# A change to a kernel

A Trainium2 kernel in raw Bass. Each change is traced through the code before it is run; then its result is given, and at the end why.

## The inputs

From the reference program:

~~~python
kernel_name = 'mk_flamingo_gated_d1_seqx_r4_ca9f71'
~~~

The reference program's inputs, by name, type and shape:

~~~text
x: float32 [4, 512, 256]
ctx_512: float32 [4, 1601, 128]
g_xattn: float32 [1]
g_ffn: float32 [1]
L0_xattn_Wk: float32 [256, 256]
L0_xattn_bk: float32 [256]
L0_xattn_Wq: float32 [256, 256]
L0_xattn_bq: float32 [256]
L0_xattn_Wv: float32 [256, 256]
L0_xattn_bv: float32 [256]
L0_xattn_Wck: float32 [128, 256]
L0_xattn_bck: float32 [256]
L0_xattn_Wcq: float32 [256, 256]
L0_xattn_bcq: float32 [256]
L0_xattn_Wcv: float32 [128, 256]
L0_xattn_bcv: float32 [256]
L0_xattn_Wp: float32 [256, 256]
L0_xattn_bp: float32 [256]
L0_ffn_sg: float32 [704, 256]
L0_ffn_su: float32 [704, 256]
L0_ffn_sd: float32 [256, 704]
L0_ffn_rg: float32 [7, 704, 256]
L0_ffn_ru: float32 [7, 704, 256]
L0_ffn_rd: float32 [7, 256, 704]
L0_ffn_wr: float32 [7, 256]
L0_ffn_rb: float32 [7]
~~~

## The kernel

This version passes the check below. Parts that the changes do not touch are left out, as marked.

~~~python
from contextlib import ExitStack
import numpy as np
import concourse.bass as bass
from concourse import mybir
F32 = mybir.dt.float32
BF16 = mybir.dt.bfloat16
U32 = mybir.dt.uint32
ACT = mybir.ActivationFunctionType
ALU = mybir.AluOpType
AX_X = mybir.AxisListType.X
P = 128
B, T, C = 4, 512, 256
TC, CC = 1601, 128
H, D = 16, 16
NB = 4
NU = B * H
TT = T // P
NT = B * TT
CT = -(-TC // P)
CTAIL = TC - (CT - 1) * P
VT = TT + CT
NE, I = 7, 704
TOP = 2
E8 = NE + 1
CH = I // 2
CUTS = [(c * CH + i, min(P, CH - i)) for c in range(2) for i in range(0, CH, P)]
IT = len(CUTS)
WE = 4 * I + IT * C
NTOK = B * T
NSLOT = (NTOK * TOP + NE * (P - 1)) // P
SHARED = NE
ROUTE_WIDTHS = [P, P, P, NT, E8 * E8, NSLOT, NSLOT + 1, TOP * NT, 1]
ROUTE_COLS = sum(ROUTE_WIDTHS)
ROUTE_AT = [(sum(ROUTE_WIDTHS[:i]), sum(ROUTE_WIDTHS[:i + 1])) for i in range(len(ROUTE_WIDTHS))]
SCALE = float(D) ** -0.5
EPS = 1e-5
LOW = -1e30
KROWS = 6 * D
MROWS = 2
VW = 32
CHUNK = 512
NCH = TC // CHUNK
TAIL = TC - NCH * CHUNK
MAX_PIECES = [("cross", qt, j) for qt in range(TT) for j in range(NCH)] + [("tail",), ("pair",), ("self", 2), ("self", 3)]
NMAX = len(MAX_PIECES)
X, Y = True, False
GROUPS = [[(X, 0, 0), (X, 1, 512)], [(X, 2, 0), (Y, 0, 512)], [(Y, 1, 0), (Y, 3, 384), (Y, 2, 512)],
          [(X, 3, 0), (X, 4, 512)], [(X, 5, 0), (X, 6, 512)], [(X, 7, 0), (X, 8, 512)],
          [(X, 9, 0), (X, 10, 512)], [(X, 11, 0), (X, 12, 512)]]
BUFFER = [0, 1, 2, 3, 4, 1, 5, 3]
BUF_AT = [0, 1024, 2048, 2816, 3840, 4864]
BUF_END = 5888
NG = len(GROUPS)
BATCHES = [[(X, 0), (X, 1), (X, 2), (Y, 0)], [(X, 3), (X, 4), (X, 5), (Y, 1)],
           [(X, 6), (X, 7), (X, 8), (Y, 2), (Y, 3)], [(X, 9), (X, 10), (X, 11), (X, 12)]]
AFTER = [1, 4, 5, 7]
NPV = 2 * len(BATCHES)
FREED = [-6, -2, -2, 0, -2, 2, 0, 4]
WHERE = {(c, kt): BUF_AT[BUFFER[g]] + c0 for g, grp in enumerate(GROUPS) for c, kt, c0 in grp}
NR = 3
CPAD = CT * P
HALF = NMAX // 2
def schedule():
    out = []
    for g in range(NG):
        tiles = [("score", g, i) for i in range(len(GROUPS[g]))]
        out += tiles[:1] + [("max", 2 * g)] + tiles[1:] + [("values", g - 3)]
        if g == 4:
            out.append(("norm",))
        if g == 6:
            out.append(("rows",))
        out.append(("max", 2 * g + 1))
    return out
OUTPUTS_AT = 11
def run_steps(eng, step):
    step(0, 0, False, True, True)
    step(1, 1, True, True, True)
    turns = (NU - 2 - 2) // NR
    with eng.Fori(0, turns) as i:
        for r in range(NR):
            step(i * NR + (r + 2), (r + 2) % NR, True, True, True)
    for u in range(NR * turns + 2, NU):
        step(u, u % NR, True, u + 1 < NU, u + 2 < NU)
TURN_AT = [16, 10, 10, 10]
PREP_CHUNKS = [(0, 401), (401, 801), (801, 1201), (1201, 1601)]
def width(cross, kt):
    return T if cross else T - kt * P
PE_ORDER = schedule()
def program(nc, a):
    ctx = ExitStack()
    with ctx:
        def sb(name, shape, dt=F32):
            return ctx.enter_context(nc.sbuf_tensor(name, shape, dt))
        def sem(name):
            return ctx.enter_context(nc.semaphore(name))
        q_parts = nc.dram_tensor("q_parts", (NU, D, 3, 2 * T), BF16, kind="Internal").ap()
        k_parts = nc.dram_tensor("k_parts", (NU, D, 3, T + TC), BF16, kind="Internal").ap()
        xn_rows = nc.dram_tensor("xn_rows", (NTOK, C), F32, kind="Internal").ap()
        y_rows = nc.dram_tensor("y_rows", (TOP * NTOK + P, C), F32, kind="Internal").ap()
        ps = ctx.enter_context(nc.psum_tensor("ps", [P, 7, 512], F32))
        ps7 = ctx.enter_context(nc.psum_tensor("ps7", [P, 512], F32))
        x = sb("x", [P, NT, C])
        xnT = sb("xnT", [P, 2, B * T])
        shared = sb("shared", [P, NT * C])
        xn = shared[:, :].rearrange("p (t c) -> p t c", t=NT)
# ... lines 106 to 112 left out
        def region(part):
            return arena[:, place[part][0]:place[part][1]]
# ... lines 115 to 152 left out
        router = sb("router", [P, 4 * NT * E8])
# ... lines 154 to 161 left out
        weight = sb("weight", [P, TOP, NT])
        tile_expert = sb("tile_expert", [P, NSLOT], U32)
        slot_table = sb("slot_table", [P, NSLOT, 2], U32)
        rt_end = [(NE - 1) * WE]
        def rt(*shape):
            n = int(np.prod(shape))
            o = rt_end[0]
            rt_end[0] += n
            assert rt_end[0] <= NE * WE
            v = arena[:, o:o + n]
            if len(shape) == 2:
                v = v.rearrange("p (a b) -> p a b", a=shape[0])
            if len(shape) == 3:
                v = v.rearrange("p (a b c) -> p a b c", a=shape[0], b=shape[1])
            return v
        rconst = rt(ROUTE_COLS)
        before, ones, slot_of, bounds, below, tile_no, tile_begin, result_row, spare_row = [
            rconst[:, c0:c1] for c0, c1 in ROUTE_AT]
        counts = rt(NT + 1, E8)
        passed = rt(E8, NT)
        ntiles = rt(E8)
        earlier = rt(E8, E8)
        start = rt(E8)
        reached = rt(NSLOT, NE - 1)
        expert_no = rt(NSLOT)
        at = rt(NT, E8)
        taken = rt(NT, E8)
        slot = rt(TOP, NT)
        slot_tile = rt(TOP, NT)
        lane = rt(TOP, NT)
        from_tile = rt(NT, NSLOT + 1)
        row_in = rt(NT, NSLOT)
        in_lane = rt(2, 4, P)
        table = rt(NSLOT)
        empty = rt(NSLOT)
        result_at = rt(NSLOT)
        back = rt(NSLOT)
# ... lines 199 to 205 left out
        yt = bv
        xgT = work[:, 0:4 * P].rearrange("p (b k t) -> p b k t", b=2, k=2)
        gate_s = work[:, 4 * P:4 * P + I].rearrange("p (c i) -> p c i", c=2)
        hid = work[:, 4 * P + I:4 * P + 2 * I].rearrange("p (c i) -> p c i", c=2)
        hidT = work[:, 4 * P + 2 * I:4 * P + 2 * I + IT * P].rearrange("p (i t) -> p i t", i=IT)
        results = [xnT[:, :, :].rearrange("p k (t c) -> p (k t) c", c=C), xn]
        names = ("loaded early x_loaded setup_done ln_done std_ready sqrt_done prep_mm prep_freed hi_done mid_done "
                 "split_done scr0 scr1 scr2 scr3 stack0 stack1 stack2 v_ready qk_done exp_done pv_done max_mm max_red "
                 "m_all m_hi m_split rows_tr rows_ready o_evac norm_mm sums_in rsum_ready y_parts y_done  dve_chain "
                 "pool_chain tail_mm tail_freed x2_ready tanh_done bias_gated x_biased logits_mm gap_ready exp2_done "
                 "rows_out took_ready counts_mm counts_out lane_ready table_mm table_out "
                 "shared_load routed_load route_load up_mm silu_done h_done down_mm acc_done gathered0 gathered1 turned xT_ready "
                 "up2_mm silu2_done h2_done h_turned hT_ready down2_mm y_ready scattered back0 back1 back2 back3 first_in stored routed").split()
        S = {n: sem(n) for n in names}
        scr = [S[f"scr{i}"] for i in range(NB)]
        stack = [S[f"stack{i}"] for i in range(NR)]
        gathered = [S["gathered0"], S["gathered1"]]
        back_in = [S[f"back{b}"] for b in range(B)]
        block = ctx.enter_context(nc.Block())
        early_loads = [
            (wck, a["Wck"]), (wcv, a["Wcv"]), (bqk[:, :, :], a["bqk"]), (bv[:, :, :], a["bvp"]),
            (ctxT[:, 0:TC], a["ctxT"][:, 0:TC]),
        ]
        EARLY = 16 * len(early_loads)
# ... lines 230 to 240 left out
        LOADED = 16 * len(weight_loads)
        def mixed(some, others):
            return [p for _, p in sorted([((i + 0.5) / len(l), p) for l in (some, others) for i, p in enumerate(l)])]
# ... lines 244 to 255 left out
        NSPLIT = len(split_of)
        FIRST = NSPLIT // B
        turn_end = {b: 1 + max(n for n, p in enumerate(pieces) if p[:2] == ("turn", b)) for b in range(B)}
        def scratch(b, t, hf, c0, c1):
            dst, at = ((q_parts, 0), (q_parts, T), (k_parts, 0), (k_parts, T))[t]
            u0 = b * H + hf * (H // 2)
            return dst[u0:u0 + H // 2, :, :, at + c0:at + c1].rearrange("u d i c -> (u d) i c")
        def place_of(t):
            return (0, 1, 2) if t < 2 else (2, 1, 0)
        @block.sync
        def _(sp):
# ... lines 267 to 271 left out
            RUNS = ((0, 48), (48, 80), (80, 96))
            def stack_load(u, r, run, q):
                d0, d1 = RUNS[run]
                n = (d1 - d0) // D
                if q:
                    dst = qst[d0:d1, r, :, :].rearrange("p i t -> p (i t)")
                    src = q_parts[bass.ds(u, 1), :, 0:n, :]
                else:
                    dst = kst[d0:d1, r, 0:T + TC]
                    src = k_parts[bass.ds(u, 1), :, 3 - n:3, :]
                sp.dma_start(dst, src.rearrange("a d i t -> (a i) d t")).then_inc(stack[r], 16)
            def stack_loads(u, r):
                for run in range(3):
                    stack_load(u, r, run, True)
                    stack_load(u, r, run, False)
            first_loads = [(r, r, run, q) for r in range(NR) for run in range(3) for q in (True, False)]
            for n, p in enumerate(pieces):
# ... lines 289 to 293 left out
                if i == 0:
                    for k in range(NB):
                        sp.wait_ge(scr[k], 16 * len(range(k, FIRST, NB)))
                    sp.wait_ge(S["pool_chain"], 6)
                if 0 <= i < len(first_loads):
                    stack_load(*first_loads[i])
                sp.wait_ge(S["split_done"], s + 1)
                sp.dma_start(scratch(b, t, hf, c0, c1), cut[:, s % NB, :, 0:c1 - c0]).then_inc(scr[s % NB], 16)
            for i in range(NB):
                sp.wait_ge(scr[i], 16 * len(range(i, NSPLIT, NB)))
            with sp.Fori(0, NU // NR - 1) as i:
                for r in range(NR):
                    sp.wait_ge(S["qk_done"], i * (NR * NG) + NG * (r + 1))
                    stack_loads(i * NR + (NR + r), r)
            sp.wait_ge(S["qk_done"], (NU - NR) * NG)
            stack_loads(NU - 1, (NU - 1) % NR)
            sp.wait_ge(S["pv_done"], NU * NPV)
            sp.dma_start(weights[:, SHARED, :], a["experts"][SHARED]).then_inc(S["shared_load"], 16)
            sp.dma_start(rconst, a["route"]).then_inc(S["route_load"], 16)
            for e in range(NE - 1):
                sp.dma_start(weights[:, e, :], a["experts"][e]).then_inc(S["routed_load"], 16)
            for b in range(B):
                sp.wait_ge(S["ln_done"], NT + TT * (b + 1))
                sp.dma_start(xn_rows[b * T:(b + 1) * T].rearrange("(t p) c -> p t c", p=P),
                             xn[:, b * TT:(b + 1) * TT, :]).then_inc(S["rows_out"], 16)
            sp.wait_ge(S["routed"], 1)
            sp.dma_start(weights[:, NE - 1, :], a["experts"][NE - 1]).then_inc(S["routed_load"], 16)
            sp.wait_ge(S["scattered"], 16 * NSLOT)
            for b in range(B):
                for k in range(TOP):
                    r0 = k * NTOK + b * T
                    sp.dma_start(results[k][:, b * TT:(b + 1) * TT, :],
                                 y_rows[r0:r0 + T].rearrange("(t p) c -> p t c", p=P)).then_inc(back_in[b], 16)
            for b in range(B):
                sp.wait_ge(S["x2_ready"], NT + TT * (b + 1))
                sp.dma_start(a["out"].rearrange("(t p) c -> p t c", p=P)[:, b * TT:(b + 1) * TT, :],
                             x[:, b * TT:(b + 1) * TT, :]).then_inc(S["stored"], 16)
            sp.wait_ge(S["stored"], 16 * B)
        @block.tensor
        def _(pe):
            def layer_turn(bank, b, k):
                for t in range(TT):
                    mm = pe.transpose(bank[:, t * P:(t + 1) * P], xn[:, b * TT + t, k * P:(k + 1) * P], ident[:, :])
                return mm
# ... lines 338 to 429 left out
            def max_rows(v):
                pe.wait_ge(S["m_split"], v + 1)
                for i in range(2):
                    for t in range(TT):
                        r = 64 + 32 * i
                        mm = pe.matmul(ps7[r:r + MROWS, t * P:(t + 1) * P], mparts[:, i, t, :], identb[:, :],
                                       start=True, stop=True)
                mm.then_inc(S["rows_tr"], 1)
# ... lines 438 to 471 left out
            def norm(u):
                for t in range(TT):
                    mm = pe.transpose(ps7[:, t * P:(t + 1) * P], osb[:, t * P:(t + 1) * P], ident[:, :])
                mm.then_inc(S["norm_mm"], 1)
# ... lines 476 to 491 left out
            def logits(b):
                pe.wait_ge(S["tail_freed"], 8 + 2 * b + 2)
                for t in range(b * TT, (b + 1) * TT):
                    for k in range(2):
                        mm = pe.matmul(ps7[:, t * E8:t * E8 + NE], xnT[:, k, t * P:(t + 1) * P], wr[:, k, :],
                                       start=(k == 0), stop=(k == 1))
                mm.then_inc(S["logits_mm"], 1)
# ... lines 499 to 523 left out
            def shared_up(tb):
                for it, (i0, m) in enumerate(CUTS):
                    k0 = tb * IT + it
                    if k0 >= 2:
                        pe.wait_ge(S["h_done"], k0 - 1)
                    for j, w in enumerate((wgs, wus)):
                        for k in range(2):
                            mm = pe.matmul(ps[0:m, 2 * (k0 % 2) + j, :], w[:, k, i0:i0 + m],
                                           xnT[:, k, tb * T:(tb + 1) * T], start=(k == 0), stop=(k == 1))
                    mm.then_inc(S["up_mm"], 1)
            def shared_down(tb):
                if tb:
                    pe.wait_ge(S["acc_done"], tb)
                pe.wait_ge(S["h_done"], (tb + 1) * IT)
                for t in range(TT):
                    out = ps[:, 4 + t // 2, (t % 2) * C:(t % 2 + 1) * C]
                    for it, (i0, m) in enumerate(CUTS):
                        mm = pe.matmul(out, hT[tb % 2][0:m, it, t * P:(t + 1) * P], wds[0:m, it, :],
                                       start=(it == 0), stop=(it == IT - 1))
                mm.then_inc(S["down_mm"], 1)
            def count_tokens():
                pe.wait_ge(S["took_ready"], 1)
                flat = took.rearrange("p t e -> p (t e)")
                out = ps[:, 6, :]
                pe.matmul(out[:, 0:NT * E8], before, flat, start=True, stop=False, skip_group_check=True)
                for j in range(1, NT):
                    pe.matmul(out[:, j * E8:NT * E8], ones, flat[:, 0:(NT - j) * E8], start=False, stop=(j == NT - 1),
                              skip_group_check=True)
                for t in range(NT):
                    mm = pe.matmul(out[:, NT * E8:(NT + 1) * E8], ones, took[:, t, :], start=(t == 0), stop=(t == NT - 1),
                                   skip_group_check=True)
                mm.then_inc(S["counts_mm"], 1)
            def fill_table(c):
                for n in range(4 * c, 4 * c + 4):
                    pe.wait_ge(S["lane_ready"], n + 1)
                    for j in range(4):
                        mm = pe.matmul(ps7[:, 0:NSLOT], in_lane[:, n % 2, j, :], row_in[:, 4 * (n % 4) + j, :],
                                       start=(n + j == 0), stop=(n == 7 and j == 3), skip_group_check=True)
                    mm.then_inc(S["table_mm"], 1)
            def turn_rows(i, b, bank=5):
                pe.wait_ge(gathered[b], (i - b) * 8 + 16)
                for k in range(2):
                    mm = pe.transpose(ps[:, bank, k * P:(k + 1) * P], xg[:, b, k * P:(k + 1) * P], ident[:, :])
                mm.then_inc(S["turned"], 1)
            def up(i, b, e):
                pe.wait_ge(S["xT_ready"], i + 1)
                for c in range(2):
                    for j in range(2):
                        for k in range(2):
                            o = (2 * j + k) * I + c * CH
                            mm = pe.matmul(ps[:, 2 * c + j, 0:CH], xgT[:, b, k, :], weights[:, bass.ds(e, 1), o:o + CH],
                                           start=(k == 0), stop=(k == 1))
                    mm.then_inc(S["up2_mm"], 1)
            def down(i, e):
                pe.wait_ge(S["hT_ready"], i * 2 + 2)
                if not (isinstance(i, int) and i == 0):
                    pe.wait_ge(S["y_ready"], i)
                for it, (i0, m) in enumerate(CUTS):
                    o = 4 * I + it * C
                    mm = pe.matmul(ps[:, 4, 0:C], hidT[0:m, it, :], weights[0:m, bass.ds(e, 1), o:o + C],
                                   start=(it == 0), stop=(it == IT - 1))
                mm.then_inc(S["down2_mm"], 1)
            def turn_hidden(i):
                for c in range(2):
                    pe.wait_ge(S["h2_done"], i * 2 + (c + 1))
                    bank = ps[:, 6, :] if c == 0 else ps7
                    for n, (i0, m) in enumerate(CUTS[3 * c:3 * c + 3]):
                        mm = pe.transpose(bank[0:m, n * P:(n + 1) * P], hid[:, c, i0 - c * CH:i0 - c * CH + m], ident[:, :])
                    mm.then_inc(S["h_turned"], 1)
            def expert_of(i):
                return pe.value_load(tile_expert[0:1, bass.ds(i, 1)], min_val=0, max_val=NE - 1)
            def turn(i, b, last):
                up(i, b, expert_of(i))
                down(i - 1, expert_of(i - 1))
                if not last:
                    turn_rows(i + 1, 1 - b)
                turn_hidden(i)
# ... lines 601 to 625 left out
        def _(act):
            act.wait_ge(S["std_ready"], 1)
            act.activation(sd[:, :], sd[:, :], ACT.Sqrt).then_inc(S["sqrt_done"], 1)
            def first_part(n):
                _, b, t, hf, c0, c1 = pieces[n]
                s = split_of[n]
                act.wait_ge(S["prep_mm"], n + 1)
                if s >= NB:
                    act.wait_ge(scr[s % NB], 16 * (s // NB))
                act.activation(cut[:, s % NB, place_of(t)[0], 0:c1 - c0], ps[:, n % 7, 0:c1 - c0], ACT.Identity,
                               bias=bqk[:, t, hf:hf + 1]).then_inc(S["hi_done"], 1)
            def second_part(n):
                _, b, t, hf, c0, c1 = pieces[n]
                s = split_of[n]
                act.wait_ge(S["prep_freed"], n + 1)
                act.activation(cut[:, s % NB, place_of(t)[1], 0:c1 - c0], res[:, s % NB, 0:c1 - c0], ACT.Copy
                               ).then_inc(S["mid_done"], 1)
# ... lines 643 to 651 left out
            def rows(v, r):
                act.wait_ge(S["rows_tr"], v + 1)
                for i in range(2):
                    p0 = 64 + 32 * i
                    act.activation(qst[KROWS:KROWS + MROWS, r, i, :], ps7[p0:p0 + MROWS, :], ACT.Copy
                                   ).then_inc(S["rows_ready"], 1)
            def sums_out(u):
                act.wait_ge(S["pv_done"], u * NPV)
                act.activation(osb[:, :], ps[:, 6, :], ACT.Copy).then_inc(S["o_evac"], 1)
# ... lines 661 to 679 left out
            for n in range(8):
                b, k = divmod(n, 2)
                act.wait_ge(S["tail_mm"], n + 1)
                act.activation(xnT[:, k, b * T:(b + 1) * T], ps[:, n % 4, :], ACT.Copy).then_inc(S["tail_freed"], 1)
            act.wait_ge(S["std_ready"], 2)
            act.activation(sd[:, :], sd[:, :], ACT.Sqrt).then_inc(S["sqrt_done"], 1)
            for n in range(8):
                b, k = divmod(n, 2)
                act.wait_ge(S["tail_mm"], 9 + NT + n)
                act.activation(xnT[:, k, b * T:(b + 1) * T], ps[:, n % 4, :], ACT.Copy).then_inc(S["tail_freed"], 1)
            act.wait_ge(S["gap_ready"], 1)
            act.activation(e2[:, :], e2[:, :], ACT.Exp).then_inc(S["exp2_done"], 1)
            def shared_silu(tb):
                for it, (i0, m) in enumerate(CUTS):
                    k0 = tb * IT + it
                    act.wait_ge(S["up_mm"], k0 + 1)
                    if k0 >= 2:
                        act.wait_ge(S["h_done"], k0 - 1)
                    else:
                        act.wait_ge(S["rows_out"], 16 * B)
                    act.activation(sg[0:m, k0 % 2, :], ps[0:m, 2 * (k0 % 2), :], ACT.Silu).then_inc(S["silu_done"], 1)
            shared_silu(0)
            act.wait_ge(S["counts_mm"], 1)
            act.activation(counts.rearrange("p t e -> p (t e)"), ps[:, 6, 0:(NT + 1) * E8], ACT.Copy).then_inc(S["counts_out"], 1)
            shared_silu(1)
            shared_silu(2)
            act.wait_ge(S["table_mm"], 8)
            act.activation(table, ps7[:, 0:NSLOT], ACT.Copy).then_inc(S["table_out"], 1)
            shared_silu(3)
            def turn(i):
                for c in range(2):
                    act.wait_ge(S["up2_mm"], i * 2 + (c + 1))
                    act.activation(gate_s[:, c, :], ps[:, 2 * c, 0:CH], ACT.Silu).then_inc(S["silu2_done"], 1)
                for c in range(2):
                    act.wait_ge(S["h_turned"], i * 2 + (c + 1))
                    bank = ps[:, 6, :] if c == 0 else ps7
                    m = CUTS[2][1]
                    act.activation(hidT[:, 3 * c:3 * c + 2, :].rearrange("p i t -> p (i t)"), bank[:, 0:2 * P], ACT.Copy)
                    act.activation(hidT[0:m, 3 * c + 2, :], bank[0:m, 2 * P:3 * P], ACT.Copy).then_inc(S["hT_ready"], 1)
            turn(0)
            with act.Fori(1, NSLOT) as i:
                turn(i)
        @block.gpsimd
        def _(pool):
# ... lines 724 to 735 left out
            for n, p in enumerate(pieces):
# ... lines 737 to 744 left out
                pool.tensor_tensor(cut[:, s % NB, place_of(t)[2], 0:w], res[:, s % NB, 0:w],
                                   cut[:, s % NB, place_of(t)[1], 0:w], ALU.subtract).then_inc(S["split_done"], 1)
            def value_copy(v, r):
                src = v_all[:, bass.ds(v, 1), :, :]
                pool.tensor_copy(vst[:, r:r + 1, :, 0:D], src).then_inc(S["v_ready"], 1)
            def head_output(u):
                v = u - 1
                dst = xn[:, bass.ds(v // H * TT, TT), bass.ds(v % H * D, D)]
                pool.wait_ge(S["y_parts"], u)
                pool.tensor_tensor(dst, yb[:, 0, :, :], yb[:, 1, :, :], ALU.add).then_inc(S["y_done"], 1)
            def step(u, r, prev, nxt, nxt2):
                if nxt:
                    if prev:
                        pool.wait_ge(S["pv_done"], u * NPV)
                    value_copy(u + 1, (r + 1) % NR)
                    pool.wait_ge(S["v_ready"], u + 2)
                if prev:
                    head_output(u)
                    pool.wait_ge(S["y_done"], u)
# ... lines 764 to 767 left out
            for t in range(NT):
                pool.tensor_tensor(x[:, t, :], x[:, t, :], bv[:, 2, :], ALU.add).then_inc(S["x_biased"], 1)
                pool.wait_ge(S["x_biased"], t + 1)
            run_steps(pool, step)
            head_output(NU)
            def gather(i):
                if i >= 2:
                    pool.wait_ge(S["turned"], i - 1)
                pool.indirect_dma_start(out=xg[:, i % 2, :], out_offset=None, in_=xn_rows,
                                        in_offset=bass.IndirectOffsetOnAxis(slot_table[:, i, 0:1], 0)
                                        ).then_inc(gathered[i % 2], 16)
            def scatter(i):
                if i:
                    pool.wait_ge(S["scattered"], i * 16)
                pool.wait_ge(S["y_ready"], i + 1)
                pool.indirect_dma_start(out=y_rows, out_offset=bass.IndirectOffsetOnAxis(slot_table[:, i, 1:2], 0),
                                        in_=yt[:, i % 2, :], in_offset=None).then_inc(S["scattered"], 16)
            pool.wait_ge(S["rows_out"], 16 * B)
            pool.wait_ge(S["routed"], 1)
            gather(0)
            gather(1)
# ... lines 789 to 793 left out
        def _(dve):
            chain = [0]
            def link(ins):
                chain[0] += 1
                ins.then_inc(S["dve_chain"], 1)
                dve.wait_ge(S["dve_chain"], chain[0])
            def normalise(k):
                for t in range(NT - 1):
                    dve.bn_aggr(mv[:, t, :], st[:, t, :])
                link(dve.bn_aggr(mv[:, NT - 1, :], st[:, NT - 1, :]))
                dve.tensor_scalar(sd[:, :], mv[:, :, 1], EPS, None, ALU.add).then_inc(S["std_ready"], 1)
                dve.wait_ge(S["sqrt_done"], k)
                link(dve.reciprocal(rs[:, :], sd[:, :]))
                for t in range(NT):
                    dve.tensor_scalar(xn[:, t, :], x[:, t, :], mv[:, t, 0:1], rs[:, t:t + 1],
                                      ALU.subtract, ALU.mult).then_inc(S["ln_done"], 1)
            dve.wait_ge(S["x_loaded"], 16)
            for t in range(NT - 1):
# ... lines 812 to 820 left out
            dve.wait_ge(S["tanh_done"], 1)
            dve.tensor_scalar(bv[:, 2, :], bv[:, 2, :], tg[:, 0:1], None, ALU.mult).then_inc(S["bias_gated"], 1)
            for n, p in enumerate(pieces):
                bk = ps[:, n % 7, :]
# ... lines 825 to 861 left out
            def max_parts(v, i):
                if i == 0:
                    dve.wait_ge(S["max_red"], v * NMAX + NMAX)
                    dve.tensor_reduce(mneg[:, 1, :], mx[:, :, :], AX_X, ALU.max).then_inc(S["m_all"], 1)
                if i == 1:
                    dve.wait_ge(S["m_all"], v + 1)
                    dve.tensor_scalar(mparts[:, :, :, 0], mneg[:, :, :], -1.0, None, ALU.mult).then_inc(S["m_hi"], 1)
                if i == 2:
                    dve.wait_ge(S["m_hi"], v + 1)
                    dve.scalar_tensor_tensor(out=mparts[:, :, :, 1], in0=mneg[:, :, :], scalar=-1.0,
                                             in1=mparts[:, :, :, 0], op0=ALU.mult, op1=ALU.subtract
                                             ).then_inc(S["m_split"], 1)
# ... lines 874 to 892 left out
            def step(u, r, prev, nxt, nxt2):
                for c in range(NMAX):
                    if c < HALF and nxt:
                        reduce_piece(u + 1, c + HALF)
                    elif c >= HALF and nxt2:
                        reduce_piece(u + 2, c - HALF)
                    if nxt and HALF - 1 <= c < HALF + 2:
                        max_parts(u + 1, c - HALF + 1)
                    if prev and OUTPUTS_AT <= c < OUTPUTS_AT + 3:
                        outputs(u, c - OUTPUTS_AT)
# ... lines 903 to 913 left out
            for t in range(NT):
                dve.wait_ge(S["tail_mm"], 9 + t)
                dve.scalar_tensor_tensor(out=x[:, t, :], in0=ps[:, 4 + t % 3, 0:C], scalar=tg[:, 0:1], in1=x[:, t, :],
                                         op0=ALU.mult, op1=ALU.add).then_inc(S["x2_ready"], 1)
                if t:
                    dve.wait_ge(S["x2_ready"], t)
                    dve.bn_stats(st[:, t - 1, :], x[:, t - 1, :])
            dve.wait_ge(S["x2_ready"], NT)
            link(dve.bn_stats(st[:, NT - 1, :], x[:, NT - 1, :]))
            normalise(2)
# ... lines 924 to 927 left out
            def first_largest(src, m, s):
                full = [P, NT, E8]
                link(dve.tensor_reduce(m[:, :], src[:, :, :], AX_X, ALU.max))
                link(dve.tensor_tensor(s[:, :, :], src[:, :, :], m[:, :].unsqueeze(2).to_broadcast(full), ALU.is_equal))
                link(dve.tensor_tensor(key[:, :, :], s[:, :, :], desc[:, :].unsqueeze(1).to_broadcast(full), ALU.mult))
                link(dve.tensor_reduce(km[:, :], key[:, :, :], AX_X, ALU.max))
                link(dve.tensor_tensor(s[:, :, :], key[:, :, :], km[:, :].unsqueeze(2).to_broadcast(full), ALU.is_equal))
# ... lines 935 to 937 left out
            first_largest(lg, m2, s2)
            dve.tensor_tensor(took, s1, s2, ALU.add).then_inc(S["took_ready"], 1)
            dve.tensor_tensor(e2[:, :], m2[:, :], m1[:, :], ALU.subtract).then_inc(S["gap_ready"], 1)
            dve.wait_ge(S["exp2_done"], 1)
            link(dve.tensor_scalar(rd[:, :], e2[:, :], 1.0, None, ALU.add))
            link(dve.reciprocal(rd[:, :], rd[:, :]))
            link(dve.tensor_scalar(weight[:, 0, :], rd[:, :], tg[:, 1:2], None, ALU.mult))
            link(dve.tensor_tensor(weight[:, 1, :], weight[:, 0, :], e2[:, :], ALU.mult))
            def shared_hidden(tb):
                if tb == 1:
                    dve.wait_ge(S["rows_out"], 16 * B)
                if tb >= 2:
                    dve.wait_ge(S["down_mm"], tb - 1)
                for it, (i0, m) in enumerate(CUTS):
                    k0 = tb * IT + it
                    dve.wait_ge(S["silu_done"], k0 + 1)
                    dve.tensor_tensor(hT[tb % 2][0:m, it, :], sg[0:m, k0 % 2, :], ps[0:m, 2 * (k0 % 2) + 1, :],
                                      ALU.mult).then_inc(S["h_done"], 1)
            def shared_out(tb):
                dve.wait_ge(S["down_mm"], tb + 1)
                for t in range(TT):
                    n = tb * TT + t
                    ins = dve.scalar_tensor_tensor(out=x[:, n, :], in0=ps[:, 4 + t // 2, (t % 2) * C:(t % 2 + 1) * C],
                                                   scalar=tg[:, 1:2], in1=x[:, n, :], op0=ALU.mult, op1=ALU.add)
                ins.then_inc(S["acc_done"], 1)
            def first_slots():
                dve.wait_ge(S["counts_out"], 1)
# ... lines 965 to 982 left out
            def table_parts(k):
# ... lines 984 to 988 left out
                                              op0=ALU.mult, op1=ALU.add))
                if k:
                    dve.wait_ge(S["table_mm"], 4)
                link(dve.tensor_tensor(row_in, from_tile[:, :, 0:NSLOT], from_tile[:, :, 1:NSLOT + 1], ALU.subtract))
                link(dve.tensor_tensor(row_in, row_in, result_row[:, k * NT:(k + 1) * NT].unsqueeze(2).to_broadcast(
                    [P, NT, NSLOT]), ALU.mult))
                full = [P, 4, P]
                for n in range(4):
                    g = 4 * k + n
# ... lines 998 to 1002 left out
            def finish_table():
                dve.wait_ge(S["table_out"], 1)
                link(dve.tensor_scalar(empty, table, 0.0, spare_row, ALU.is_equal, ALU.mult))
                link(dve.scalar_tensor_tensor(out=result_at, in0=table, scalar=-1.0, in1=empty, op0=ALU.add, op1=ALU.add))
                link(dve.tensor_copy(slot_table[:, :, 1], result_at))
                for k in range(TOP):
                    link(dve.tensor_scalar(back, result_at, float((k + 1) * NTOK), -float(NTOK), ALU.is_ge, ALU.mult))
                    link(dve.tensor_tensor(empty, result_at if k == 0 else empty, back, ALU.add))
                dve.tensor_copy(slot_table[:, :, 0], empty).then_inc(S["routed"], 1)
            def rows_turned(i, b, bank=5):
                dve.wait_ge(S["turned"], i + 1)
                dve.tensor_copy(xgT[:, b, :, :].rearrange("p k t -> p (k t)"), ps[:, bank, 0:2 * P]).then_inc(S["xT_ready"], 1)
            def hidden(i):
                for c in range(2):
                    dve.wait_ge(S["silu2_done"], i * 2 + (c + 1))
                    dve.tensor_tensor(hid[:, c, :], gate_s[:, c, :], ps[:, 2 * c + 1, 0:CH], ALU.mult).then_inc(S["h2_done"], 1)
            def result(i, b, first):
                if not first:
                    dve.wait_ge(S["scattered"], i * 16 - 16)
                dve.wait_ge(S["down2_mm"], i + 1)
                dve.tensor_copy(yt[:, b, :], ps[:, 4, 0:C]).then_inc(S["y_ready"], 1)
            def turn(i, b, first):
                hidden(i)
                result(i - 1, 1 - b, first)
                rows_turned(i + 1, 1 - b)
# ... lines 1028 to 1047 left out
            hidden(NSLOT - 1)
            result(NSLOT - 2, 0, False)
            result(NSLOT - 1, 1, False)
            dve.wait_ge(S["acc_done"], B)
            for b in range(B):
                dve.wait_ge(back_in[b], 32)
                for k in range(TOP):
                    for t in range(b * TT, (b + 1) * TT):
                        if k:
                            dve.wait_ge(S["first_in"], t + 1)
                        dve.scalar_tensor_tensor(out=x[:, t, :], in0=results[k][:, t, :], scalar=weight[:, k, t:t + 1],
                                                 in1=x[:, t, :], op0=ALU.mult, op1=ALU.add
                                                 ).then_inc(S["x2_ready" if k else "first_in"], 1)
def kernel(**inputs):
    import numpy as np
    import concourse.bacc as bacc
    from concourse.bass_utils import run_bass_kernel_spmd
    i = {k.replace("L0_xattn_", "").replace("L0_ffn_", ""): np.asarray(v) for k, v in inputs.items()}
    def over(v, n):
        return np.broadcast_to(v.reshape(1, n), (P, n))
    future = np.triu(np.full((P, P), LOW, np.float32), 1)
    masks = np.concatenate([np.zeros((P, P), np.float32), future, np.full((P, P), LOW, np.float32), future.T], axis=1)
    lane = np.arange(P).reshape(P, 1)
    rows = np.arange(TOP * NT).reshape(1, TOP * NT) * P
    route = np.concatenate([np.triu(np.ones((P, P)), 1), np.ones((P, P)), over(np.arange(P), P), over(np.arange(NT) * P, NT),
                            over(np.tril(np.ones((E8, E8)), -1), E8 * E8), over(np.arange(NSLOT), NSLOT),
                            over(np.arange(NSLOT + 1) * P, NSLOT + 1), rows + lane + 1, TOP * NTOK + lane + 1],
                           axis=1).astype(np.float32)
    def expert_weights(g, u, d):
        dn = np.zeros((P, IT, C), np.float32)
        for it, (i0, m) in enumerate(CUTS):
            dn[:m, it] = d.T[i0:i0 + m]
        up = [w.T.reshape(2, P, I).transpose(1, 0, 2).reshape(P, 2 * I) for w in (g, u)]
        return np.concatenate(up + [dn.reshape(P, IT * C)], axis=1)
    experts = [expert_weights(i["rg"][e], i["ru"][e], i["rd"][e]) for e in range(NE)]
    experts.append(expert_weights(i["sg"], i["su"], i["sd"]))
    arrays = {
        "x": i["x"].reshape(B * T, C),
        "ctxT": i["ctx_512"].transpose(2, 0, 1).reshape(CC, B * TC),
        "Wq": i["Wq"], "Wcq": i["Wcq"], "Wk": i["Wk"], "Wck": i["Wck"], "Wv": i["Wv"], "Wcv": i["Wcv"], "Wp": i["Wp"],
        "bqk": np.stack([i[n].reshape(2, P).T for n in ("bq", "bcq", "bk", "bck")], axis=1),
        "bvp": np.stack([over(i[n], C) for n in ("bv", "bcv", "bp")], axis=1),
        "gates": np.concatenate([over(i["g_xattn"], 1), over(i["g_ffn"], 1)], axis=1),
        "wrT": i["wr"].T,
        "rb": np.concatenate([over(i["rb"], NE), np.zeros((P, 1), np.float32)], axis=1),
        "experts": np.stack(experts), "route": route,
        "ident": np.eye(P, dtype=np.float32), "masks": masks,
        "desc": over(np.arange(E8, 0, -1).astype(np.float32), E8),
    }
    arrays = {k: np.ascontiguousarray(v) for k, v in arrays.items()}
    nc = bacc.Bacc("TRN2", target_bir_lowering=False, num_devices=1)
    aps = {k: nc.dram_tensor("in_" + k, v.shape, F32, kind="ExternalInput").ap() for k, v in arrays.items()}
    aps["out"] = nc.dram_tensor("out", (B * T, C), F32, kind="ExternalOutput").ap()
    program(nc, aps)
    r = run_bass_kernel_spmd(nc, [{"in_" + k: v for k, v in arrays.items()}], core_ids=[0])
    return r.results[0]["out"].reshape(B, T, C)
~~~

## The check

Each version is built for the chip and then run in the instruction-level simulator with its race detector on. The run must end, and the outputs must be finite and agree with the reference within bounds. A version can fail by a data race, a semaphore race, a deadlock, NaN or inf, wrong values, a read of memory that it has not written, or a refusal by the build. The simulator fills memory that was never written with NaN and refuses most reads of bytes that still belong to an earlier tile. The race detector takes semaphore waits and drains, with what follows from them, as order. Queue order serves between TensorE's matmuls and transposes, except in the row-tile case below; on another engine it does not order a compute instruction's write after an earlier compute instruction's read, whatever the distance. It also counts as data races, when nothing orders them, two engines on one PSUM bank and 32-partition quadrant, reads included; two matmuls from different row tiles of one tiling mode into one bank and quadrant; and two Pool instructions in which different Q7 cores both read or both write the same 16 partitions, the cores being counted from each operand's start partition. A wait on an engine's compute instruction covers its earlier compute instructions. Most reads of SBUF or PSUM bytes last written under another tensor's name are refused, padding included.

## Change 1, to the kernel above

~~~diff
--- before.py
+++ after.py
@@ -29,7 +29,7 @@
 NTOK = B * T
 NSLOT = (NTOK * TOP + NE * (P - 1)) // P
 SHARED = NE
-ROUTE_WIDTHS = [P, P, P, NT, E8 * E8, NSLOT, NSLOT + 1, TOP * NT, 1]
+ROUTE_WIDTHS = [P, P, P, NT, E8 * E8, NSLOT, NSLOT + 1, NT, 1]
 ROUTE_COLS = sum(ROUTE_WIDTHS)
 ROUTE_AT = [(sum(ROUTE_WIDTHS[:i]), sum(ROUTE_WIDTHS[:i + 1])) for i in range(len(ROUTE_WIDTHS))]
 SCALE = float(D) ** -0.5
@@ -96,7 +96,6 @@
         q_parts = nc.dram_tensor("q_parts", (NU, D, 3, 2 * T), BF16, kind="Internal").ap()
         k_parts = nc.dram_tensor("k_parts", (NU, D, 3, T + TC), BF16, kind="Internal").ap()
         xn_rows = nc.dram_tensor("xn_rows", (NTOK, C), F32, kind="Internal").ap()
-        y_rows = nc.dram_tensor("y_rows", (TOP * NTOK + P, C), F32, kind="Internal").ap()
         ps = ctx.enter_context(nc.psum_tensor("ps", [P, 7, 512], F32))
         ps7 = ctx.enter_context(nc.psum_tensor("ps7", [P, 512], F32))
         x = sb("x", [P, NT, C])
@@ -162,6 +161,7 @@
         weight = sb("weight", [P, TOP, NT])
         tile_expert = sb("tile_expert", [P, NSLOT], U32)
         slot_table = sb("slot_table", [P, NSLOT, 2], U32)
+        slot_weight = router[:, 0:NSLOT]
         rt_end = [(NE - 1) * WE]
         def rt(*shape):
             n = int(np.prod(shape))
@@ -175,14 +175,12 @@
                 v = v.rearrange("p (a b c) -> p a b c", a=shape[0], b=shape[1])
             return v
         rconst = rt(ROUTE_COLS)
-        before, ones, slot_of, bounds, below, tile_no, tile_begin, result_row, spare_row = [
+        before, ones, slot_of, bounds, below, tile_no, tile_begin, token_no, spare_row = [
             rconst[:, c0:c1] for c0, c1 in ROUTE_AT]
         counts = rt(NT + 1, E8)
-        passed = rt(E8, NT)
         ntiles = rt(E8)
         earlier = rt(E8, E8)
         start = rt(E8)
-        reached = rt(NSLOT, NE - 1)
         expert_no = rt(NSLOT)
         at = rt(NT, E8)
         taken = rt(NT, E8)
@@ -190,8 +188,11 @@
         slot_tile = rt(TOP, NT)
         lane = rt(TOP, NT)
         from_tile = rt(NT, NSLOT + 1)
-        row_in = rt(NT, NSLOT)
+        row_in = rt(NT, 2 * NSLOT)
         in_lane = rt(2, 4, P)
+        lanes = in_lane.rearrange("p a b c -> p (a b c)")
+        passed = lanes[:, 0:E8 * NT].rearrange("p (e t) -> p e t", e=E8)
+        reached = lanes[:, E8 * NT:E8 * NT + NSLOT * (NE - 1)].rearrange("p (i e) -> p i e", i=NSLOT)
         table = rt(NSLOT)
         empty = rt(NSLOT)
         result_at = rt(NSLOT)
@@ -208,19 +209,17 @@
         gate_s = work[:, 4 * P:4 * P + I].rearrange("p (c i) -> p c i", c=2)
         hid = work[:, 4 * P + I:4 * P + 2 * I].rearrange("p (c i) -> p c i", c=2)
         hidT = work[:, 4 * P + 2 * I:4 * P + 2 * I + IT * P].rearrange("p (i t) -> p i t", i=IT)
-        results = [xnT[:, :, :].rearrange("p k (t c) -> p (k t) c", c=C), xn]
         names = ("loaded early x_loaded setup_done ln_done std_ready sqrt_done prep_mm prep_freed hi_done mid_done "
                  "split_done scr0 scr1 scr2 scr3 stack0 stack1 stack2 v_ready qk_done exp_done pv_done max_mm max_red "
                  "m_all m_hi m_split rows_tr rows_ready o_evac norm_mm sums_in rsum_ready y_parts y_done  dve_chain "
                  "pool_chain tail_mm tail_freed x2_ready tanh_done bias_gated x_biased logits_mm gap_ready exp2_done "
                  "rows_out took_ready counts_mm counts_out lane_ready table_mm table_out "
                  "shared_load routed_load route_load up_mm silu_done h_done down_mm acc_done gathered0 gathered1 turned xT_ready "
-                 "up2_mm silu2_done h2_done h_turned hT_ready down2_mm y_ready scattered back0 back1 back2 back3 first_in stored routed").split()
+                 "up2_mm silu2_done h2_done h_turned hT_ready down2_mm y_ready scattered based routed").split()
         S = {n: sem(n) for n in names}
         scr = [S[f"scr{i}"] for i in range(NB)]
         stack = [S[f"stack{i}"] for i in range(NR)]
         gathered = [S["gathered0"], S["gathered1"]]
-        back_in = [S[f"back{b}"] for b in range(B)]
         block = ctx.enter_context(nc.Block())
         early_loads = [
             (wck, a["Wck"]), (wcv, a["Wcv"]), (bqk[:, :, :], a["bqk"]), (bv[:, :, :], a["bvp"]),
@@ -316,19 +315,15 @@
                 sp.wait_ge(S["ln_done"], NT + TT * (b + 1))
                 sp.dma_start(xn_rows[b * T:(b + 1) * T].rearrange("(t p) c -> p t c", p=P),
                              xn[:, b * TT:(b + 1) * TT, :]).then_inc(S["rows_out"], 16)
+            sp.dma_start(a["out"][NTOK:NTOK + P], xn[:, NT - 1, :]).then_inc(S["based"], 16)
             sp.wait_ge(S["routed"], 1)
             sp.dma_start(weights[:, NE - 1, :], a["experts"][NE - 1]).then_inc(S["routed_load"], 16)
+            for b in range(B):
+                sp.wait_ge(S["acc_done"], b + 1)
+                sp.dma_start(a["out"][b * T:(b + 1) * T].rearrange("(t p) c -> p t c", p=P),
+                             x[:, b * TT:(b + 1) * TT, :]).then_inc(S["based"], 16)
+            sp.wait_ge(S["based"], 16 * (B + 1))
             sp.wait_ge(S["scattered"], 16 * NSLOT)
-            for b in range(B):
-                for k in range(TOP):
-                    r0 = k * NTOK + b * T
-                    sp.dma_start(results[k][:, b * TT:(b + 1) * TT, :],
-                                 y_rows[r0:r0 + T].rearrange("(t p) c -> p t c", p=P)).then_inc(back_in[b], 16)
-            for b in range(B):
-                sp.wait_ge(S["x2_ready"], NT + TT * (b + 1))
-                sp.dma_start(a["out"].rearrange("(t p) c -> p t c", p=P)[:, b * TT:(b + 1) * TT, :],
-                             x[:, b * TT:(b + 1) * TT, :]).then_inc(S["stored"], 16)
-            sp.wait_ge(S["stored"], 16 * B)
         @block.tensor
         def _(pe):
             def layer_turn(bank, b, k):
@@ -557,7 +552,7 @@
                 for n in range(4 * c, 4 * c + 4):
                     pe.wait_ge(S["lane_ready"], n + 1)
                     for j in range(4):
-                        mm = pe.matmul(ps7[:, 0:NSLOT], in_lane[:, n % 2, j, :], row_in[:, 4 * (n % 4) + j, :],
+                        mm = pe.matmul(ps7[:, 0:2 * NSLOT], in_lane[:, n % 2, j, :], row_in[:, 4 * (n % 4) + j, :],
                                        start=(n + j == 0), stop=(n == 7 and j == 3), skip_group_check=True)
                     mm.then_inc(S["table_mm"], 1)
             def turn_rows(i, b, bank=5):
@@ -704,7 +699,8 @@
             shared_silu(1)
             shared_silu(2)
             act.wait_ge(S["table_mm"], 8)
-            act.activation(table, ps7[:, 0:NSLOT], ACT.Copy).then_inc(S["table_out"], 1)
+            act.activation(table, ps7[:, 0:NSLOT], ACT.Copy)
+            act.activation(slot_weight[:, :], ps7[:, NSLOT:2 * NSLOT], ACT.Copy).then_inc(S["table_out"], 1)
             shared_silu(3)
             def turn(i):
                 for c in range(2):
@@ -779,9 +775,11 @@
             def scatter(i):
                 if i:
                     pool.wait_ge(S["scattered"], i * 16)
+                else:
+                    pool.wait_ge(S["based"], 16 * (B + 1))
                 pool.wait_ge(S["y_ready"], i + 1)
-                pool.indirect_dma_start(out=y_rows, out_offset=bass.IndirectOffsetOnAxis(slot_table[:, i, 1:2], 0),
-                                        in_=yt[:, i % 2, :], in_offset=None).then_inc(S["scattered"], 16)
+                pool.indirect_dma_start(out=a["out"], out_offset=bass.IndirectOffsetOnAxis(slot_table[:, i, 1:2], 0),
+                                        in_=yt[:, i % 2, :], in_offset=None, compute_op=ALU.add).then_inc(S["scattered"], 16)
             pool.wait_ge(S["rows_out"], 16 * B)
             pool.wait_ge(S["routed"], 1)
             gather(0)
@@ -989,9 +987,13 @@
                                               op0=ALU.mult, op1=ALU.add))
                 if k:
                     dve.wait_ge(S["table_mm"], 4)
-                link(dve.tensor_tensor(row_in, from_tile[:, :, 0:NSLOT], from_tile[:, :, 1:NSLOT + 1], ALU.subtract))
-                link(dve.tensor_tensor(row_in, row_in, result_row[:, k * NT:(k + 1) * NT].unsqueeze(2).to_broadcast(
-                    [P, NT, NSLOT]), ALU.mult))
+                full = [P, NT, NSLOT]
+                link(dve.tensor_tensor(row_in[:, :, NSLOT:2 * NSLOT], from_tile[:, :, 0:NSLOT], from_tile[:, :, 1:NSLOT + 1],
+                                       ALU.subtract))
+                link(dve.tensor_tensor(row_in[:, :, 0:NSLOT], row_in[:, :, NSLOT:2 * NSLOT],
+                                       token_no.unsqueeze(2).to_broadcast(full), ALU.mult))
+                link(dve.tensor_tensor(row_in[:, :, NSLOT:2 * NSLOT], row_in[:, :, NSLOT:2 * NSLOT],
+                                       weight[:, k, :].unsqueeze(2).to_broadcast(full), ALU.mult))
                 full = [P, 4, P]
                 for n in range(4):
                     g = 4 * k + n
@@ -1005,10 +1007,9 @@
                 link(dve.tensor_scalar(empty, table, 0.0, spare_row, ALU.is_equal, ALU.mult))
                 link(dve.scalar_tensor_tensor(out=result_at, in0=table, scalar=-1.0, in1=empty, op0=ALU.add, op1=ALU.add))
                 link(dve.tensor_copy(slot_table[:, :, 1], result_at))
-                for k in range(TOP):
-                    link(dve.tensor_scalar(back, result_at, float((k + 1) * NTOK), -float(NTOK), ALU.is_ge, ALU.mult))
-                    link(dve.tensor_tensor(empty, result_at if k == 0 else empty, back, ALU.add))
-                dve.tensor_copy(slot_table[:, :, 0], empty).then_inc(S["routed"], 1)
+                link(dve.tensor_scalar(back, result_at, float(NTOK), -float(NTOK), ALU.is_ge, ALU.mult))
+                link(dve.tensor_tensor(back, result_at, back, ALU.add))
+                dve.tensor_copy(slot_table[:, :, 0], back).then_inc(S["routed"], 1)
             def rows_turned(i, b, bank=5):
                 dve.wait_ge(S["turned"], i + 1)
                 dve.tensor_copy(xgT[:, b, :, :].rearrange("p k t -> p (k t)"), ps[:, bank, 0:2 * P]).then_inc(S["xT_ready"], 1)
@@ -1020,7 +1021,8 @@
                 if not first:
                     dve.wait_ge(S["scattered"], i * 16 - 16)
                 dve.wait_ge(S["down2_mm"], i + 1)
-                dve.tensor_copy(yt[:, b, :], ps[:, 4, 0:C]).then_inc(S["y_ready"], 1)
+                dve.tensor_scalar(yt[:, b, :], ps[:, 4, 0:C], slot_weight[:, bass.ds(i, 1)], None, ALU.mult
+                                  ).then_inc(S["y_ready"], 1)
             def turn(i, b, first):
                 hidden(i)
                 result(i - 1, 1 - b, first)
@@ -1048,16 +1050,6 @@
             hidden(NSLOT - 1)
             result(NSLOT - 2, 0, False)
             result(NSLOT - 1, 1, False)
-            dve.wait_ge(S["acc_done"], B)
-            for b in range(B):
-                dve.wait_ge(back_in[b], 32)
-                for k in range(TOP):
-                    for t in range(b * TT, (b + 1) * TT):
-                        if k:
-                            dve.wait_ge(S["first_in"], t + 1)
-                        dve.scalar_tensor_tensor(out=x[:, t, :], in0=results[k][:, t, :], scalar=weight[:, k, t:t + 1],
-                                                 in1=x[:, t, :], op0=ALU.mult, op1=ALU.add
-                                                 ).then_inc(S["x2_ready" if k else "first_in"], 1)
 def kernel(**inputs):
     import numpy as np
     import concourse.bacc as bacc
@@ -1068,10 +1060,10 @@
     future = np.triu(np.full((P, P), LOW, np.float32), 1)
     masks = np.concatenate([np.zeros((P, P), np.float32), future, np.full((P, P), LOW, np.float32), future.T], axis=1)
     lane = np.arange(P).reshape(P, 1)
-    rows = np.arange(TOP * NT).reshape(1, TOP * NT) * P
+    tokens = np.arange(NT).reshape(1, NT) * P + lane
     route = np.concatenate([np.triu(np.ones((P, P)), 1), np.ones((P, P)), over(np.arange(P), P), over(np.arange(NT) * P, NT),
                             over(np.tril(np.ones((E8, E8)), -1), E8 * E8), over(np.arange(NSLOT), NSLOT),
-                            over(np.arange(NSLOT + 1) * P, NSLOT + 1), rows + lane + 1, TOP * NTOK + lane + 1],
+                            over(np.arange(NSLOT + 1) * P, NSLOT + 1), tokens + 1, NTOK + lane + 1],
                            axis=1).astype(np.float32)
     def expert_weights(g, u, d):
         dn = np.zeros((P, IT, C), np.float32)
@@ -1097,7 +1089,7 @@
     arrays = {k: np.ascontiguousarray(v) for k, v in arrays.items()}
     nc = bacc.Bacc("TRN2", target_bir_lowering=False, num_devices=1)
     aps = {k: nc.dram_tensor("in_" + k, v.shape, F32, kind="ExternalInput").ap() for k, v in arrays.items()}
-    aps["out"] = nc.dram_tensor("out", (B * T, C), F32, kind="ExternalOutput").ap()
+    aps["out"] = nc.dram_tensor("out", (NTOK + P, C), F32, kind="ExternalOutput").ap()
     program(nc, aps)
     r = run_bass_kernel_spmd(nc, [{"in_" + k: v for k, v in arrays.items()}], core_ids=[0])
-    return r.results[0]["out"].reshape(B, T, C)
+    return r.results[0]["out"][0:NTOK].reshape(B, T, C)
~~~

### Trace

1. The diff in order.
- `ROUTE_WIDTHS`: the eighth width goes from `TOP * NT` to `NT`.
- `y_rows` is removed from DRAM.
- `slot_weight = router[:, 0:NSLOT]` is a new view.
- `token_no` replaces `result_row`. `passed` and `reached` become views of `in_lane`. `row_in` doubles its last dim.
- `results`, `back0..3`, `first_in` and `stored` go; semaphore `based` comes.
- SP: a new DMA from `xn[:, NT - 1, :]` to `out[NTOK:NTOK + P]`, four DMAs of `x` to `out`, and a `based` wait. The reloads of `y_rows` and the final stores go.
- PE `fill_table`: 2 * NSLOT columns of `ps7`.
- ACT: a second copy, into `slot_weight`.
- Pool: scatter 0 waits for `based`; scatters add into `out`.
- DVE `table_parts`: `row_in` in three instructions. `finish_table` is shorter. `result` scales by `slot_weight`. The last combine goes.
- Host: `tokens`, the spare row constant, `out` with NTOK + P rows.

2. Sizes. NSLOT = (4096 + 889) // 128 = 38. Route columns are 384 + 16 + 64 + 38 + 39 + 16 + 1 = 558. The host concatenates 128, 128, 128, 16, 64, 38, 39, 16, 1, which is also 558.

CH = 352 gives three cuts per half, so IT = 6 and WE = 2816 + 1536 = 4352. The printed `rt` calls now take 558 + 136 + 8 + 64 + 8 + 38 + 128 + 128 + 32 + 32 + 32 + 624 + 1216 + 1024 + 4 * 38 = 4180 columns. The assert allows 4352, so 172 columns, 688 bytes, are left. Lines 199 to 205 are not printed; no printed line there calls `rt`.

3. Do `passed` (128 columns) and `reached` (228) fit in `lanes` (1024)? They end at 356. Their lifetime against the first write of `in_lane` sits in `first_slots` and `table_parts`, both partly left out. That cannot be settled from the print, and it is not counted.

4. Table arithmetic. The first instruction puts the 0/1 membership in the upper half of `row_in`. The second writes membership * `token_no` in the lower half, and the third scales the upper half in place by `weight[:, k, :]`. Each is in `link`, which waits for `dve_chain`, so every read precedes the next write.

For k = 1, `dve.wait_ge(S["table_mm"], 4)` holds the rewrite until groups 0 to 3 have read `row_in`. `weight` is finished by linked instructions earlier on DVE. The matmul output is 76 fp32 columns, inside one bank.

5. Indices. An occupied slot gives `table` = token + 1 and `result_at` = token. An empty slot on lane p gives -1 + (2048 + p + 1) = 2048 + p, a row that `out` now has, the last being 2175. The gather index subtracts 2048 where `result_at` >= 2048, giving p, a valid row of `xn_rows`.

Are destination rows repeated within one scatter? A slot tile belongs to one expert, a token takes two different experts, and empty lanes have distinct rows. They are unique, as the Trainium skill's DMA page demands for an accumulating scatter.

6. `slot_weight`. ACT writes it after `table_mm` >= 8, and its `table_out` increment is on that second copy. DVE waits `table_out` in `finish_table`, before any `result`. PE overwrites `ps7` in `turn_hidden` only after `h2_done`, which follows `silu2_done` of ACT instructions issued after both copies. A fp32 PSUM input with one `[P, 1]` scalar from SBUF is an ordinary VectorE operand pair.

7. Accumulates. Scatter i waits `scattered` >= 16 i, so no two are in flight together. Scatter 0 waits `based` >= 80: one spare-row DMA and four base DMAs, 5 * 16 = 80, so the total means that all have landed. The base DMA of batch b waits `acc_done` >= b + 1, after the last instruction of `shared_out(b)`. Pool starts on SP descriptors that need `routed`, and nothing printed before `acc_done` needs `scattered`: on DVE, `result(2)` is the first to wait for 16.

8. The added spare-row DMA. Its line is `sp.dma_start(a["out"][NTOK:NTOK + P], xn[:, NT - 1, :]).then_inc(S["based"], 16)`. Its source is valid at issue, because SP has waited `ln_done` >= 16 + 16 = 32. Question: who overwrites `xn` next, and does that writer wait for this read?

`xn` is a view of `shared`, NT * C = 4096 fp32 columns; `xn[:, 15, :]` is columns 3840 to 4095. Two waits tell what else lives there. In `shared_silu`, for k0 < 2, `act.wait_ge(S["rows_out"], 16 * B)` stands before the write of `sg`. In `shared_hidden`, `if tb == 1: dve.wait_ge(S["rows_out"], 16 * B)` stands before the first write of `hT[1]`. The `rows_out` DMAs read `xn` and write `xn_rows`; ACT and DVE do not touch `xn_rows` here, so these waits protect `xn` from being overwritten while it is read.

9. Does the overlay reach the last 256 columns? `sg[0:m, k0 % 2, :]` holds two 512-column planes, 1024 columns. `hT[1]` holds 6 * 512 = 3072. Both are live together, so they are disjoint, and 1024 + 3072 = 4096 is the exact width of `shared`. The declarations are among the left-out lines, but either order covers columns 3840 to 4095 with one of the two.

10. Is the new read ordered before those writes? `rows_out` reaches 64 from the four earlier DMAs only; the fifth raises `based`. The Trainium skill's DMA page says that DMAs from one issuing engine have no completion order, so `rows_out` at 64 says nothing about the fifth, which may not even have been issued.

`based` is waited only by `scatter(0)` on Pool and by SP at the end. ACT's k0 = 0 goes ahead at `up_mm` 1 and `rows_out` 64; DVE's `hT[1]` write for k0 = 6 needs `rows_out` 64 and `silu_done` 7. No chain leads from the fifth DMA to either. The read of `xn[:, 15, :]` and the overwrite are unordered. The values would not matter, since spare rows are dropped by `[0:NTOK]`, but the detector counts the access itself.

11. Remaining removals. `x2_ready`, `first_in`, `stored` and `back_in` waits all go with their increments, except that `x2_ready` keeps its attention-part waits and increments. SP ends on `based` 80 and `scattered` 608, both reached.

12. Weighing. Table arithmetic, scatter indices, accumulate order and the `slot_weight` hand-over close. The spare-row DMA does not: its read of `xn` is followed by `sg` or `hT[1]` writes that wait for `rows_out` only, on every schedule. The one inference is the overlay, carried by the two `rows_out` waits and the exact 4096-column sum. The forecast is a data race in SBUF between that DMA and ACT or DVE.

Verdict before the run: it fails with a data race (chance of passing: 8 in 100).

### Result

The version failed with a data race.

~~~text
RaceCondition: Single-core race (core 0)
WRITE(shared) without proper synchronization with prior op READ(shared) that updates based to 16, but this WRITE only waited on based >= 0. The prior op is SDMA packets on HWDGE queue of SP (qSPDynamicHW) engines 0,1,2,3,4,5,6,7,8,9,10,11,12,13,14,15 (#470 on engine 0).
Prior Instruction I-325 :  SP DMACopy out=[dt.float32@out_set+524288:[[256, 128], [1, 256]]] in=[dt.float32@shared_set+3840:[[4096, 128], [1, 256]]] queue=qSPDynamicHW mode=Copy oob_is_err=True cce_op=AluOpType.bypass single_packet=False ant_dge_precooked=True  update:S[based]+=16
Current Instruction I-5340 : DVE TensorTensor wait:S[silu_done]>=12 out=[dt.float32@shared_set+3584:[[4096, 96], [1, 512]]] in=[dt.float32@shared_set+512:[[4096, 96], [1, 512]], dt.float32@ps_set+1536:[[3584, 96], [1, 512]]] op=AluOpType.mult  update:S[h_done]++1
~~~

## Trying a fix

Step 10 found it. I-325 is the spare-row DMA, reading `shared` columns 3840 to 4095; I-5340 is DVE's `hT[1]` product for k0 = 11, writing 3584 to 4095 after `silu_done` 12. ACT's first `sg` write can supply the missing `based` wait.

~~~diff
--- before.py
+++ after.py
@@ -693,4 +693,5 @@
                     else:
                         act.wait_ge(S["rows_out"], 16 * B)
+                        act.wait_ge(S["based"], 16)
                     act.activation(sg[0:m, k0 % 2, :], ps[0:m, 2 * (k0 % 2), :], ACT.Silu).then_inc(S["silu_done"], 1)
             shared_silu(0)
~~~

ACT waits for `based` 16 before its first `silu_done`, so DVE's write at `silu_done` 12 follows the read. Later `based` increments need `acc_done`, which follows `down_mm`, `h_done` and those ACT waits, so none can fill the count early. The spare-row DMA needs nothing from `shared_silu`, so no cycle arises. The remaining risk is an unprinted lifetime in `in_lane` or `router`, which the first race may have hidden. Chance of passing: 83 in 100.

The patched version passed the check.

The pass confirms that one wait on ACT orders DVE's later write, with no deadlock and no early count on `based`; the patched version was not run on a chip. It cures the fault. It orders more than the fault needs: `sg`, in columns 0 to 1023, now also waits for a read it does not touch. DVE's `tb == 1` wait is nearer, and by the printed code a wait for `based` 16 there could not be filled early: SP waits for `routed` before its base DMAs, and `routed` needs `table_out`, which ACT raises only after `shared_silu(2)` and so after `h_done` 16. That version was not run.

## Why change 1 failed

The deciding rule is the check's: a read and a write of the same bytes that nothing orders are a race. The Trainium skill's page "DMA: Bandwidth & Descriptors" adds that completion is not FIFO per issuing engine. Before the change the four `rows_out` DMAs were the only printed ones that read the normalised rows there, so 64 covered every such read.

On a chip (not run) only rows 2048 to 2175 of `out` could be corrupted, and `[0:NTOK]` drops them, so by the code only the checker objects.

The trace in hindsight. The forecast was right, and steps 8 and 10 decided it. Step 9 inferred the overlay from plane widths and waits, the declarations being unprinted; the message confirms it, with `sg`'s second plane at 512 and `hT[1]`'s sixth plane at 1024 + 5 * 512 = 3584. That narrows step 12's "`sg` or `hT[1]` writes" to `hT[1]`. It also puts the first colliding trip at k0 = 11, and `shared_hidden(3)` writes the same plane again at k0 = 23; the k0 = 6 of step 10 is where the wait stands. Step 3's doubt over `passed` and `reached` rested on left-out lines; the patched version leaves those views alone and passes, which settles it for the simulator.

To carry over. When a DMA is added that reads a buffer later reused under another view, check that a wait, or a chain of waits, orders the reuse after this DMA's completion: a full count on a semaphore raised only by the older DMAs does not cover it.
